# A change to a kernel

A Trainium2 kernel in Tile for eight cores. Each change is traced through the code before it is run; then its result is given, and at the end why.

## The inputs

From the reference program:

~~~python
kernel_name = 'mk_hybrid_d1_jaxref_r4_f88e99'
~~~

The reference program's inputs, by name, type and shape, before any split over the cores:

~~~text
L0_attn_a_x: bfloat16 [8, 1024, 256]
L0_attn_a_ln_w: bfloat16 [256]
L0_attn_a_ln_b: bfloat16 [256]
L0_attn_a_Wq: bfloat16 [256, 256]
L0_attn_a_Wk: bfloat16 [256, 256]
L0_attn_a_Wv: bfloat16 [256, 512]
L0_attn_a_Wg: bfloat16 [256, 512]
L0_attn_a_g_norm_w: bfloat16 [128]
L0_attn_a_Wo: bfloat16 [512, 256]
L0_attn_b_wq: bfloat16 [256, 256]
L0_attn_b_bq: bfloat16 [256]
L0_attn_b_wk: bfloat16 [256, 256]
L0_attn_b_bk: bfloat16 [256]
L0_attn_b_wv: bfloat16 [256, 256]
L0_attn_b_bv: bfloat16 [256]
L0_attn_b_wo: bfloat16 [256, 256]
L0_attn_b_bo: bfloat16 [256]
L0_attn_b_rel_bias: bfloat16 [32, 16]
L0_ffn_W_r: bfloat16 [256, 256]
L0_ffn_W_k: bfloat16 [256, 256]
L0_ffn_W_v: bfloat16 [256, 256]
L0_ffn_mu_r: bfloat16 [256]
L0_ffn_mu_k: bfloat16 [256]
~~~

## The kernel

This version passes the check below.

~~~python
import math
import ml_dtypes
import numpy as np
import concourse.bass as bass
from concourse import mybir
from concourse.libnrt import PhysicalAddress
from concourse.replica_groups import (
    get_dma_mask_from_physical,
    logical_to_physical_core_id,
)
BF = mybir.dt.bfloat16
F32 = mybir.dt.float32
ACT = mybir.ActivationFunctionType
ALU = mybir.AluOpType
EPS = 1e-5
T, D, NB = 1024, 256, 8
bf16 = ml_dtypes.bfloat16
def input_shard_spec():
    return {"L0_attn_a_x": (("core_a", "core_b", "hbm"), None, None)}
def _tables():
    p = np.arange(128)
    t = np.arange(T)
    d = p % 64
    inv = 1.0 / 10000.0 ** (np.arange(0, 64, 2, dtype=np.float64) / 64)
    ang = t[None, :] * inv[d % 32][:, None]
    sign = np.where(d < 32, -1.0, 1.0)[:, None]
    cos, sin = np.cos(ang), np.sin(ang) * sign
    cs = np.zeros((128, NB, 2, 4, 128))
    for s in range(4):
        pair = s % 2
        h = 2 * pair + p // 64
        g = np.log(1.0 - 2.0 ** (-5.0 - h))[:, None] * (t[None, :] + 1)
        w = np.exp(g) * 64**-0.5 if s < 2 else np.exp(-g)
        cs[:, :, 0, s, :] = (cos * w).reshape(128, NB, 128)
        cs[:, :, 1, s, :] = (sin * w).reshape(128, NB, 128)
    ident = np.eye(128)
    flip = np.eye(128)[::-1]
    causal = (p[None, :] >= p[:, None]).astype(np.float64)
    same = (p[:, None] // 32 == p[None, :] // 32).astype(np.float64)
    pick = same * (p[:, None] % 32 < 16) * (p[None, :] % 32 == 16)
    ones = np.ones((128, 1))
    n = np.arange(384) - 127
    bucket = np.where(
        n < 16,
        np.maximum(n, 0),
        np.minimum(
            31,
            16
            + (
                np.log(np.maximum(n, 1).astype(np.float32) / np.float32(16))
                / np.float32(np.log(128 / 16))
                * np.float32(16)
            ).astype(np.int32),
        ),
    )
    oneh = np.zeros((128, 384 + 128))
    oneh[bucket, np.arange(384)] += 1.0
    oneh[31, :384] -= 1.0
    oneh[0, 384:] += 1.0
    oneh[31, 384:] -= 1.0
    const = np.concatenate([ident, causal, flip, same, pick, oneh, ones, (p % 32 == 16).astype(np.float64)[:, None]], axis=1)
    return cs.astype(bf16), const.astype(bf16)
def kernel(tc, ins, outs):
    nc = tc.nc
    v, g, a, pe, sp = nc.vector, nc.gpsimd, nc.scalar, nc.tensor, nc.sync
    out = outs[0]
    cs_np, const_np = _tables()
    cs_d = nc.inline_tensor(cs_np.reshape(128, -1), name="rope_tab")
    const_d = nc.inline_tensor(const_np, name="const_tab")
    NC_ = const_np.shape[1]
    kc_d = nc.dram_tensor("standin_scratch", [4, 128], BF)
    toep_d = nc.dram_tensor("toep_scratch", [16, 384], BF)
    groups = [list(range(8))]
    with (
        tc.sbuf_pool(name="const", bufs=1) as cp,
        tc.sbuf_pool(name="state", bufs=1) as st,
        tc.sbuf_pool(name="ovl", bufs=1) as ov,
        tc.sbuf_pool(name="work", bufs=3) as wk,
        tc.sbuf_pool(name="probs", bufs=4) as pr,
        tc.psum_pool(name="psc", bufs=2) as psc,
        tc.psum_pool(name="pacc", bufs=1) as pacc,
        tc.psum_pool(name="pre", bufs=2) as pre,
        tc.psum_pool(name="pff", bufs=1) as pff,
    ):
        x_all = st.tile([128, NB, D], BF, name="x_all")
        x_in = ins["L0_attn_a_x"][0].rearrange("(n p) d -> p n d", p=128)
        const = cp.tile([128, NC_], BF, name="const")
        cs = ov.tile([128, NB, 2, 4, 128], BF, name="cs", offset=16384)
        cs_src = cs_d[:].rearrange("p (n c s t) -> p n c s t", n=NB, c=2, s=4)
        def wload(name, kt, n, off=None):
            if off is None:
                t_ = cp.tile([128, kt, n], BF, name=name)
            else:
                t_ = ov.tile([128, kt, n], BF, name=name, offset=off)
            sp.dma_start(t_[:], ins[name].rearrange("(k p) n -> p k n", p=128))
            return t_
        vrow = ov.tile([16, 128], BF, name="vrow", offset=7168)
        brow = ov.tile([8, 4, 32], BF, name="brow", offset=7424)
        g.memset(brow[:], 0.0)
        relb = cp.tile([128, 16], BF, name="relb")
        g.memset(relb[:], 0.0)
        sp.dma_start(x_all[:, 0:2], x_in[:, 0:2])
        sp.dma_start(const[:, 0:256], const_d[:, 0:256])
        wq = wload("L0_attn_a_Wq", 2, 256)
        wk_ = wload("L0_attn_a_Wk", 2, 256)
        vecs = [("L0_attn_a_ln_w", 2), ("L0_attn_a_ln_b", 2), ("L0_ffn_mu_r", 2), ("L0_ffn_mu_k", 2), ("L0_attn_a_g_norm_w", 1)]
        row = 0
        for nm, k in vecs:
            sp.dma_start(vrow[row:row + k, :], ins[nm].rearrange("(k p) -> k p", p=128))
            row += k
        sp.dma_start(cs[:, 0], cs_src[:, 0])
        wv = wload("L0_attn_a_Wv", 2, 512)
        wg = wload("L0_attn_a_Wg", 2, 512)
        sp.dma_start(cs[:, 1], cs_src[:, 1])
        raw = {}
        def rload(i, nm):
            raw[nm] = wload(nm, 2, 256, off=1024 * i)
        sp.dma_start(const[:, 256:NC_], const_d[:, 256:NC_])
        sp.dma_start(relb[0:32, :], ins["L0_attn_b_rel_bias"][:, :])
        rload(0, "L0_ffn_W_r")
        rload(1, "L0_ffn_W_k")
        rload(2, "L0_ffn_W_v")
        wo_r = wload("L0_attn_a_Wo", 4, 256)
        rload(3, "L0_attn_b_wk")
        rload(4, "L0_attn_b_wq")
        for i, nm in enumerate(["L0_attn_b_bq", "L0_attn_b_bk"]):
            sp.dma_start(brow[4 * i:4 * i + 4, :, 0:16], ins[nm].rearrange("(g r i) -> g r i", g=4, r=4))
        sp.dma_start(x_all[:, 2:8], x_in[:, 2:8])
        sp.dma_start(cs[:, 2:4], cs_src[:, 2:4])
        rload(5, "L0_attn_b_wv")
        bvb = cp.tile([128, 256], BF, name="bvb")
        bob = cp.tile([128, 256], BF, name="bob")
        sp.dma_start(bvb[:], ins["L0_attn_b_bv"][:].partition_broadcast(128))
        sp.dma_start(bob[:], ins["L0_attn_b_bo"][:].partition_broadcast(128))
        rload(6, "L0_attn_b_wo")
        sp.dma_start(cs[:, 4:8], cs_src[:, 4:8])
        ident = const[:, 0:128]
        causal = const[:, 128:256]
        flip = const[:, 256:384]
        same = const[:, 384:512]
        pick = const[:, 512:640]
        oneh = const[:, 640:1024]
        oneh0 = const[:, 1024:1152]
        onec = const[:, 1152:1153]
        wqr = cp.tile([128, 2, 256], BF, name="wqr")
        wkr = cp.tile([128, 2, 256], BF, name="wkr")
        for src, dst, cp_ in ((wq, wqr, a.copy), (wk_, wkr, g.tensor_copy)):
            sv = src[:].rearrange("p k (h e) -> p (k h) e", e=64)
            dv = dst[:].rearrange("p k (h e) -> p (k h) e", e=64)
            cp_(dv[:, :, 0:32], sv[:, :, 32:64])
            cp_(dv[:, :, 32:64], sv[:, :, 0:32])
        psw = pacc.tile([128, 16], BF, name="ps_vecs", tag="acc")
        pe.transpose(psw[:, 0:9], vrow[0:9, :], ident[0:9, 0:9])
        vf = cp.tile([128, 16], F32, name="vf")
        v.tensor_copy(vf[:, 0:9], psw[:, 0:9])
        lnwf, lnbf, gnwf = vf[:, 0:2], vf[:, 2:4], vf[:, 8:9]
        muf = vf[:, 4:8]
        nmuf = vf[:, 9:13]
        wo_s = wo_r
        bqk = cp.tile([128, 8], BF, name="bqk")
        def setup_scales():
            v.tensor_scalar(nmuf, muf, -1.0, 1.0, ALU.mult, ALU.add)
            v.tensor_scalar(wo_s[:], wo_r[:], gnwf, 0.5, ALU.mult, ALU.mult)
        def setup_bqk():
            ps = pacc.tile([128, 8], BF, name="ps_bqk", tag="acc")
            pe.transpose(ps[:], brow[:].rearrange("g r i -> g (r i)"), ident[0:8, 0:8])
            v.tensor_copy(bqk[:], ps[:])
        def wtrans(nm, key):
            ps = pacc.tile([128, 4, 128], BF, name="ps_tr", tag="acc")
            r_ = raw[nm]
            for kt in range(2):
                for dt_ in range(2):
                    pe.transpose(ps[:, kt * 2 + dt_, :], r_[:, dt_, kt * 128:kt * 128 + 128], ident)
            return ps
        def wplain(nm, scale=None):
            ps = wtrans(nm, nm)
            t_ = cp.tile([128, 2, 256], BF, name="T" + nm)
            src = ps[:].rearrange("p (k d) e -> p k (d e)", k=2)
            if scale is None:
                v.tensor_copy(t_[:], src)
            else:
                v.tensor_scalar(t_[:], src, scale, None, ALU.mult)
            return t_
        def wslot(nm):
            ps = wtrans(nm, nm)
            t_ = cp.tile([128, 2, 16, 32], BF, name="S" + nm)
            v.memset(t_[:].rearrange("p k h e -> p (k h e)").bitcast(F32), 0.0)
            v.tensor_copy(t_[:, :, :, 0:16], ps[:].rearrange("p (k d) (h e) -> p k (d h) e", k=2, e=16))
            return t_
        def setup_standin():
            sqw = wk.tile([128, 2, 512], BF, name="sqw", bufs=1)
            wf = W["bk"][:].rearrange("p k h e -> p k (h e)")
            a.activation(sqw[:], wf, ACT.Square)
            ps = pacc.tile([128, 4], F32, name="ps_kn", tag="acc")
            for gi in range(4):
                for kt in range(2):
                    pe.matmul(ps[:, gi:gi + 1], lhsT=sqw[:, kt, gi * 128:gi * 128 + 128], rhs=onec, start=(kt == 0), stop=(kt == 1))
            bsq = wk.tile([128, 4], F32, name="bsq", bufs=1)
            v.tensor_tensor(bsq[:], bqk[:, 4:8], bqk[:, 4:8], ALU.mult)
            nsq = wk.tile([128, 4], BF, name="nsq", bufs=1)
            v.tensor_tensor(nsq[:], ps[:], bsq[:], ALU.add)
            ps2 = pacc.tile([128, 4], F32, name="ps_kn2", tag="acc")
            pe.matmul(ps2[:], lhsT=same, rhs=nsq[:], start=True, stop=True)
            yield
            ks = wk.tile([128, 4], F32, name="ks", bufs=1)
            v.tensor_copy(ks[:], ps2[:])
            kr_ = wk.tile([128, 4], F32, name="krms", bufs=1)
            g.tensor_tensor(kr_[:], ks[:], phalf[:], ALU.pow)
            kb_ = wk.tile([128, 4], BF, name="krmsb", bufs=1)
            v.tensor_scalar(kb_[:], kr_[:], -2.3 / 3.19, None, ALU.mult)
            v.tensor_tensor(Wc[:], pick.unsqueeze(1).to_broadcast([128, 4, 128]), kb_[:].unsqueeze(2).to_broadcast([128, 4, 128]), ALU.mult)
            kcol = wk.tile([128, 4], BF, name="kcol", bufs=1)
            v.tensor_scalar(kcol[:], kr_[:], 1.15 / 3.19, None, ALU.mult)
            yield
            pst = pacc.tile([4, 128], BF, name="ps_kc", tag="acc")
            pe.transpose(pst[:], kcol[:], ident)
            krow = wk.tile([4, 128], BF, name="krow", bufs=1)
            v.tensor_copy(krow[:], pst[:])
            sp.dma_start(kc_d[:], krow[:])
            kbc = wk.tile([128, 16], BF, name="kbc", bufs=1)
            kcv = kc_d[:].rearrange("g (r i) -> (g r) i", i=32)[:, 0]
            sp.dma_start(kbc[:], kcv.partition_broadcast(128))
            wsum = wk.tile([128, 2, 16], F32, name="wsum", bufs=1)
            v.tensor_reduce(wsum[:], W["bq"][:, :, :, 0:16], axis=mybir.AxisListType.X, op=ALU.add)
            v.tensor_tensor(W["bq"][:, :, :, 16], wsum[:], kbc[:].unsqueeze(1).to_broadcast([128, 2, 16]), ALU.mult)
            v.tensor_tensor(bqk[:, 4:8], bqk[:, 4:8], onerow[:], ALU.add)
        def wshift(nm, m):
            ps = wtrans(nm, nm)
            ta = cp.tile([128, 2, 256], BF, name="A" + nm)
            tb_ = cp.tile([128, 2, 256], BF, name="B" + nm)
            src = ps[:].rearrange("p (k d) e -> p k (d e)", k=2)
            for kt in range(2):
                v.tensor_scalar(ta[:, kt], src[:, kt], muf[:, m * 2 + kt:m * 2 + kt + 1], None, ALU.mult)
                v.tensor_scalar(tb_[:, kt], src[:, kt], nmuf[:, m * 2 + kt:m * 2 + kt + 1], None, ALU.mult)
            return ta, tb_
        nhalf = cp.tile([128, 4], F32, name="nhalf")
        v.memset(nhalf[:], -0.5)
        phalf = cp.tile([128, 4], F32, name="phalf")
        v.memset(phalf[:], 0.5)
        Wc = cp.tile([128, 4, 128], BF, name="Wc")
        onerow = cp.tile([128, 4], BF, name="onerow")
        pickrow = const[:, 1153:1154]
        v.tensor_copy(onerow[:], pickrow.to_broadcast([128, 4]))
        ET = cp.tile([128, 16, 2, 128], BF, name="ET")
        e0 = cp.tile([128, 16], BF, name="e0")
        def setup_bias():
            psv = pacc.tile([16, 384], F32, name="ps_vec", tag="acc")
            pe.matmul(psv[:], lhsT=relb[:], rhs=oneh, start=True, stop=True)
            vec = wk.tile([16, 384], BF, name="vec", bufs=1)
            a.activation(vec[:], psv[:], ACT.Exp)
            sp.dma_start(toep_d[:], vec[:])
            rev = ov.tile([128, 16, 256], BF, name="rev", offset=8192)
            td = toep_d[:]
            sp.dma_start(rev[:], bass.AP(tensor=td.tensor, offset=0, ap=[[1, 128], [384, 16], [1, 256]]))
            return rev
        def flip_bias(rev):
            for i in range(8):
                psf = pacc.tile([128, 2, 2, 128], F32, name="ps_flip", tag="acc")
                pe.matmul(psf[:].rearrange("p a b c -> p (a b c)"), lhsT=flip, rhs=rev[:, 2 * i:2 * i + 2, :].rearrange("p a b -> p (a b)"), start=True, stop=True)
                for j in range(2):
                    (a.copy if j else v.tensor_copy)(ET[:, 2 * i:2 * i + 2, j, :], psf[:, :, 1 - j, :])
                yield
            ps0 = pacc.tile([128, 16], F32, name="ps_e0", tag="acc")
            pe.matmul(ps0[:], lhsT=oneh0, rhs=relb[:], start=True, stop=True)
            a.activation(e0[:], ps0[:], ACT.Exp)
            yield
        xlT = [st.tile([128, 2, 1 + T], BF, name=f"xlT{i}") for i in range(2)]
        for t_ in xlT:
            g.memset(t_[:, :, 0:1], 0.0)
        KT = st.tile([128, 4, T], BF, name="KT")
        Qc = st.tile([128, 4, T], BF, name="Qc")
        Qr = [st.tile([128, 16, 128], BF, name=f"Qr{i}") for i in range(2)]
        for i, t_ in enumerate(Qr):
            (v if i % 2 else g).memset(t_[:].rearrange("p h t -> p (h t)").bitcast(F32), 0.0)
        accS = st.tile([128, NB, 272], F32, name="accS")
        Vp = st.tile([128, NB, 16, 17], BF, name="Vp")
        Vf = st.tile([128, NB, 16, 17], BF, name="Vf")
        S32 = st.tile([128, 2, 128], F32, name="S32")
        Sb = [st.tile([128, 2, 128], BF, name=f"Sb{i}") for i in range(2)]
        qm = [st.tile([128, 2, 2, 128], BF, name=f"qm{i}") for i in range(2)]
        for t_ in qm:
            g.memset(t_[:], 0.0)
        g.memset(Vp[:, :, :, 16:17], 1.0)
        yout = st.tile([128, NB, D], BF, name="yout")
        def ln_stats(src):
            st6 = wk.tile([128, 6], F32, name="st6")
            mv = wk.tile([128, 2], F32, name="mv")
            v.bn_stats(st6[:], src)
            v.bn_aggr(mv[:], st6[:])
            return mv
        def norm_T(src, k):
            st6 = wk.tile([128, 2, 6], F32, name="st6p")
            mv = wk.tile([128, 2, 2], F32, name="mvp")
            for i in range(k):
                v.bn_stats(st6[:, i], src[:, i])
            for i in range(k):
                v.bn_aggr(mv[:, i], st6[:, i])
            ve = wk.tile([128, 2], F32, name="vep")
            r_ = wk.tile([128, 2], F32, name="rrp")
            v.tensor_scalar(ve[:, 0:k], mv[:, 0:k, 1], EPS, None, ALU.add)
            g.tensor_tensor(r_[:, 0:k], ve[:, 0:k], nhalf[:, 0:k], ALU.pow)
            xn = wk.tile([128, 2, 256], BF, name="xn", bufs=2)
            ps = pff.tile([128, 2, 2, 128], BF, name="ps_nT", tag="ps")
            for i in range(k):
                v.tensor_scalar(xn[:, i], src[:, i], mv[:, i, 0:1], r_[:, i:i + 1], ALU.subtract, ALU.mult)
                for kt in range(2):
                    pe.transpose(ps[:, kt, i, :], xn[:, i, kt * 128:kt * 128 + 128], ident)
            return ps
        x2b = st.tile([128, NB, D], F32, name="x2b")
        shift = st.tile([128, NB], F32, name="shift")
        def retention(n, x1):
            xt = x_all[:, n, :]
            early = n < 4
            mv = ln_stats(xt)
            ve = wk.tile([128, 2], F32, name="ve2")
            rr = wk.tile([128, 2], F32, name="rr2")
            v.tensor_scalar(ve[:, 0:1], mv[:, 1:2], EPS, None, ALU.add)
            v.tensor_scalar(ve[:, 1:2], mv[:, 1:2], 1.0 + EPS, EPS * EPS, ALU.mult, ALU.add)
            g.tensor_tensor(rr[:], ve[:], nhalf[:, 0:2], ALU.pow)
            nn = wk.tile([128, 256], BF, name="nn")
            v.tensor_scalar(nn[:], xt, mv[:, 0:1], rr[:, 1:2], ALU.subtract, ALU.mult)
            psn = pre.tile([128, 2, 128], BF, name="ps_nn", tag="ps")
            for kt in range(2):
                pe.transpose(psn[:, kt, :], nn[:, kt * 128:kt * 128 + 128], ident)
            r1 = wk.tile([128, 1], F32, name="r1")
            v.tensor_scalar(r1[:], rr[:, 0:1], 1.0, None, ALU.add)
            v.tensor_tensor(shift[:, n:n + 1], mv[:, 0:1], rr[:, 0:1], ALU.mult)
            nT = wk.tile([128, 2, 128], BF, name="nT")
            for kt in range(2):
                a.activation(nT[:, kt, :], psn[:, kt, :], ACT.Identity, bias=lnbf[:, kt:kt + 1], scale=lnwf[:, kt:kt + 1])
            yield
            if early:
                psqr = psc.tile([128, 2, 4, 128], F32, name="ps_q", tag="s")
                psq, psr = psqr[:, 0], psqr[:, 1]
            else:
                psq = pre.tile([128, 4, 128], F32, name="ps_q", tag="ps")[:]
                psr = pre.tile([128, 4, 128], F32, name="ps_r", tag="ps")[:]
            for ps, w0, w1 in ((psq, wq, wk_), (psr, wqr, wkr)):
                for s in range(4):
                    w = w0 if s < 2 else w1
                    for kt in range(2):
                        pe.matmul(ps[:, s, :], lhsT=w[:, kt, (s % 2) * 128:(s % 2) * 128 + 128], rhs=nT[:, kt, :], start=(kt == 0), stop=(kt == 1))
            rcs = wk.tile([128, 2, 4, 128], BF, name="rcs", bufs=2)
            rc, rs = rcs[:, 0], rcs[:, 1]
            if early:
                a.copy(rcs[:].rearrange("p a b c -> p (a b c)"), psqr[:].rearrange("p a b c -> p (a b c)"))
                v.tensor_tensor(rcs[:], rcs[:], cs[:, n], ALU.mult)
            else:
                v.tensor_tensor(rc[:], psq, cs[:, n, 0], ALU.mult)
                v.tensor_tensor(rs[:], psr, cs[:, n, 1], ALU.mult)
            kT = wk.tile([128, 2, 128], BF, name="kT")
            v.tensor_tensor(kT[:], rc[:, 2:4], rs[:, 2:4], ALU.add)
            qmt = qm[n % 2]
            v.tensor_tensor(qmt[0:64, :, 0, :], rc[0:64, 0:2], rs[0:64, 0:2], ALU.add)
            v.tensor_tensor(qmt[64:128, :, 1, :], rc[64:128, 0:2], rs[64:128, 0:2], ALU.add)
            yield
            if early:
                psvg = psc.tile([128, 2, 512], F32, name="ps_vg", tag="s")
                psv, psg = psvg[:, 0], psvg[:, 1]
            else:
                psv = pre.tile([128, 512], F32, name="ps_v", tag="ps")[:]
                psg = pre.tile([128, 512], F32, name="ps_g", tag="ps")[:]
            for kt in range(2):
                pe.matmul(psv, lhsT=nT[:, kt, :], rhs=wv[:, kt, :], start=(kt == 0), stop=(kt == 1))
            vb = wk.tile([128, 512], BF, name="vb")
            a.copy(vb[:], psv)
            for kt in range(2):
                pe.matmul(psg, lhsT=nT[:, kt, :], rhs=wg[:, kt, :], start=(kt == 0), stop=(kt == 1))
            tg = wk.tile([128, 512], BF, name="tg")
            a.activation(tg[:], psg, ACT.Tanh, scale=0.5)
            sg = tg
            v.scalar_tensor_tensor(sg[:], tg[:], 1.0, psg, ALU.add, ALU.mult)
            yield
            if n < NB - 1:
                psk = pre.tile([128, 2, 128], BF, name="ps_k", tag="ps")
                for pair in range(2):
                    pe.transpose(psk[:, pair, :], kT[:, pair, :], ident)
                kt_ = wk.tile([128, 2, 128], BF, name="ktok")
                v.tensor_copy(kt_[:], psk[:])
                psm = pre.tile([128, 2, 128], F32, name="ps_m", tag="ps")
                for h_ in range(4):
                    o_ = 64 * (h_ % 2)
                    pe.matmul(psm[o_:o_ + 64, h_ // 2, :], lhsT=kt_[:, h_ // 2, o_:o_ + 64], rhs=vb[:, h_ * 128:h_ * 128 + 128], start=True, stop=True)
                if n == 0:
                    v.tensor_copy(S32[:], psm[:])
                else:
                    v.tensor_tensor(S32[:], psm[:], S32[:], ALU.add)
                a.copy(Sb[(n + 1) % 2][:], S32[:])
            yield
            psa = pre.tile([128, 4, 128], F32, name="ps_a", tag="ps")
            for pair in range(2):
                pe.matmul(psa[:, 2 * pair:2 * pair + 2, :].rearrange("p a b -> p (a b)"), lhsT=kT[:, pair, :], rhs=qmt[:, pair].rearrange("p a b -> p (a b)"), start=True, stop=True)
            am = wk.tile([128, 4, 128], BF, name="am")
            v.tensor_tensor(am[:], psa[:], causal.unsqueeze(1).to_broadcast([128, 4, 128]), ALU.mult)
            pso = pre.tile([128, 4, 128], F32, name="ps_o", tag="ps")
            for h_ in range(4):
                pe.matmul(pso[:, h_, :], lhsT=am[:, h_, :], rhs=vb[:, h_ * 128:h_ * 128 + 128], start=True, stop=(n == 0))
                if n > 0:
                    pe.matmul(pso[:, h_, :], lhsT=qmt[:, h_ // 2, h_ % 2, :], rhs=Sb[n % 2][:, h_ // 2, :], start=False, stop=True)
            yield
            ss = wk.tile([128, 4], F32, name="ss")
            sq = wk.tile([128, 512], BF, name="sq", bufs=1)
            for h_ in range(4):
                a.activation(sq[:, h_ * 128:h_ * 128 + 128], pso[:, h_, :], ACT.Square, scale=128.0**-0.5, accum_out=ss[:, h_:h_ + 1])
            sse = wk.tile([128, 4], F32, name="sse")
            ro = wk.tile([128, 4], F32, name="ro")
            v.tensor_scalar(sse[:], ss[:], EPS, None, ALU.add)
            g.tensor_tensor(ro[:], sse[:], nhalf[:], ALU.pow)
            og = wk.tile([128, 4, 128], BF, name="og")
            v.tensor_tensor(og[:].rearrange("p a b -> p (a b)"), pso[:].rearrange("p a b -> p (a b)"), sg[:], ALU.mult)
            ogn = og
            g.tensor_tensor(ogn[:], og[:], ro[:].unsqueeze(2).to_broadcast([128, 4, 128]), ALU.mult)
            yield
            pst = pre.tile([128, 4, 128], BF, name="ps_ot", tag="ps")
            for h_ in range(4):
                pe.transpose(pst[:, h_, :], ogn[:, h_, :], ident)
            oT = wk.tile([128, 4, 128], BF, name="oT")
            (a.copy if early else v.tensor_copy)(oT[:], pst[:])
            yield
            psy = pre.tile([128, 256], F32, name="ps_y", tag="ps")
            for h_ in range(4):
                pe.matmul(psy[:], lhsT=oT[:, h_, :], rhs=wo_s[:, h_, :], start=(h_ == 0), stop=(h_ == 3))
            v.scalar_tensor_tensor(x1, xt, r1[:, 0:1], psy[:], ALU.mult, ALU.add)
            yield
        def ffn(n, k, xin, which, dst):
            ps = norm_T(xin, k)
            xT = xlT[which]
            lo = n * 128
            v.tensor_copy(xT[:, :, 1 + lo:1 + lo + k * 128].rearrange("p a (b t) -> p a b t", t=128), ps[:, :, 0:k])
            yield
            psr = pff.tile([128, 2, 256], F32, name="ps_r", tag="ps")
            for i in range(k):
                for j, (w, o_) in enumerate(((W["ra"], 1), (W["rb"], 0))):
                    for kt in range(2):
                        b0 = lo + o_ + i * 128
                        pe.matmul(psr[:, i], lhsT=xT[:, kt, b0:b0 + 128], rhs=w[:, kt, :], start=(j == 0 and kt == 0), stop=(j == 1 and kt == 1))
            tr = wk.tile([128, 2, 256], BF, name="tr", bufs=2)
            a.activation(tr[:, 0:k], psr[:, 0:k], ACT.Tanh, scale=0.5)
            yield
            psk = pff.tile([128, 2, 256], F32, name="ps_fk", tag="ps")
            kr = wk.tile([128, 2, 256], BF, name="kr", bufs=2)
            kw = k * 128
            for dt_ in range(2):
                for j, (w, o_) in enumerate(((W["ka"], 1), (W["kb"], 0))):
                    for kt in range(2):
                        pe.matmul(psk[:, dt_, 0:kw], lhsT=w[:, kt, dt_ * 128:dt_ * 128 + 128], rhs=xT[:, kt, lo + o_:lo + o_ + kw], start=(j == 0 and kt == 0), stop=(j == 1 and kt == 1))
            a.activation(kr[:, :, 0:kw], psk[:, :, 0:kw], ACT.Relu)
            v.tensor_tensor(kr[:, :, 0:kw], kr[:, :, 0:kw], kr[:, :, 0:kw], ALU.mult)
            yield
            psv = pff.tile([128, 2, 256], F32, name="ps_fv", tag="ps")
            for i in range(k):
                for dt_ in range(2):
                    pe.matmul(psv[:, i], lhsT=kr[:, dt_, i * 128:i * 128 + 128], rhs=W["vt"][:, dt_, :], start=(dt_ == 0), stop=(dt_ == 1))
            y = wk.tile([128, 2, 256], F32, name="y", bufs=1)
            v.scalar_tensor_tensor(y[:, 0:k], tr[:, 0:k], 1.0, psv[:, 0:k], ALU.add, ALU.mult)
            yield
            g.tensor_tensor(dst, y[:, 0:k], xin, ALU.add)
            yield
        def qkv(n, x2):
            ps = norm_T(x2, 2)
            xT = wk.tile([128, 2, 256], BF, name="xbT", bufs=2)
            v.tensor_copy(xT[:], ps[:].rearrange("p a b t -> p a (b t)"))
            yield
            tok = slice(n * 128, n * 128 + 256)
            def proj(ps_, w, half, last):
                for s in range(2):
                    sl = 2 * half + s
                    for kt in range(2):
                        pe.matmul(ps_[:, s, :], lhsT=w[:, kt, sl * 4:sl * 4 + 4, :].rearrange("p h e -> p (h e)"), rhs=xT[:, kt, :], start=(s == 0 and kt == 0), stop=(last and s == 1 and kt == 1), skip_group_check=True)
            for half in range(2):
                h2 = slice(2 * half, 2 * half + 2)
                psk = pff.tile([128, 2, 256], F32, name="ps_bk", tag="ps")
                proj(psk, W["bk"], half, True)
                v.tensor_tensor(KT[:, h2, tok], psk[:], bqk[:, 4 + 2 * half:6 + 2 * half].unsqueeze(2).to_broadcast([128, 2, 256]), ALU.add)
                yield
                psq = pff.tile([128, 2, 256], F32, name="ps_bq", tag="ps")
                proj(psq, W["bq"], half, False)
                qa = wk.tile([128, 2, 256], BF, name="qa", bufs=2)
                a.activation(qa[:], psq[:], ACT.Relu)
                for s in range(2):
                    pe.matmul(psq[:, s, :], lhsT=Wc[:, 2 * half + s, :], rhs=qa[:, s, :], start=False, stop=(s == 1), skip_group_check=True)
                v.tensor_tensor(Qc[:, h2, tok], psq[:], bqk[:, 2 * half:2 * half + 2].unsqueeze(2).to_broadcast([128, 2, 256]), ALU.add)
                yield
            psv = pff.tile([128, 2, 256], F32, name="ps_bv", tag="ps")
            for i in range(2):
                for kt in range(2):
                    pe.matmul(psv[:, i], lhsT=xT[:, kt, i * 128:i * 128 + 128], rhs=W["bv"][:, kt, :], start=(kt == 0), stop=(kt == 1))
            for i in range(2):
                v.tensor_tensor(Vp[:, n + i, :, 0:16], psv[:, i].rearrange("p (h e) -> p h e", e=16), bvb[:].rearrange("p (h e) -> p h e", e=16), ALU.add)
                g.tensor_tensor(Vf[:, n + i], Vp[:, n + i], e0[:].unsqueeze(2).to_broadcast([128, 16, 17]), ALU.mult)
            yield
        nq = [0]
        def load_q(n):
            t_ = Qr[nq[0] % len(Qr)]
            nq[0] += 1
            tv = t_[:].rearrange("p (g r) t -> p g r t", r=4)
            for r in range(4):
                rs_ = slice(32 * r, 32 * r + 32)
                sp.dma_start(tv[rs_, :, r, :], Qc[rs_, :, n * 128:n * 128 + 128])
            return t_
        def wave(J):
            return [(q, [J] if q < 2 * J else list(range(J + 1))) for q in range(2 * J + 2)]
        def group(J, n, kps):
            qt = load_q(n)
            todo = [(kp, hg) for kp in kps for hg in range(4)]
            acc = pacc.tile([128, 512], F32, name="acc")
            held = None
            def pv(kp, hg, p, first, last):
                for i in range(4):
                    h_ = 4 * hg + i
                    for k in range(2):
                        kb = 2 * kp + k
                        vv = Vf if kb > n else Vp
                        pe.matmul(acc[:, h_ * 17:h_ * 17 + 17], lhsT=p[:, i, k, :], rhs=vv[:, kb, h_, :], start=(first and i == 0 and k == 0), stop=(last and i == 3 and k == 1), skip_group_check=True)
            for idx, (kp, hg) in enumerate(todo):
                s = psc.tile([128, 4, 2, 128], F32, name="s")
                for i in range(4):
                    for k in range(2):
                        kb = 2 * kp + k
                        pe.matmul(s[:, i, k, :], lhsT=KT[:, hg, kb * 128:kb * 128 + 128], rhs=qt[:, 4 * hg + i, :], start=True, stop=True, skip_group_check=True)
                p = pr.tile([128, 4, 2, 128], BF, name="p")
                a.activation(p[:].rearrange("p a b c -> p (a b c)"), s[:].rearrange("p a b c -> p (a b c)"), ACT.Exp, scale=0.25)
                hs = slice(4 * hg, 4 * hg + 4)
                if kp == n // 2 and n % 2 == 1:
                    v.tensor_tensor(p[:], p[:], ET[:, hs], ALU.mult)
                elif kp == n // 2:
                    v.tensor_tensor(p[:, :, 0, :], p[:, :, 0, :], ET[:, hs, 1, :], ALU.mult)
                elif n % 2 == 0 and kp == n // 2 - 1:
                    v.tensor_tensor(p[:, :, 1, :], p[:, :, 1, :], ET[:, hs, 0, :], ALU.mult)
                if held is not None:
                    pv(*held, False)
                held = (kp, hg, p, idx == 0)
                yield
            pv(*held, True)
            if n // 2 == J:
                v.tensor_copy(accS[:, n], acc[:, 0:272])
            else:
                v.tensor_tensor(accS[:, n], acc[:, 0:272], accS[:, n], ALU.add)
        def attn_out(n, x3):
            av = accS[:, n].rearrange("p (h e) -> p h e", e=17)
            rl = wk.tile([128, 16], F32, name="rl")
            v.reciprocal(rl[:], av[:, :, 16])
            an = wk.tile([128, 16, 16], BF, name="an")
            v.tensor_tensor(an[:], av[:, :, 0:16], rl[:].unsqueeze(2).to_broadcast([128, 16, 16]), ALU.mult)
            ps = pff.tile([128, 2, 128], BF, name="ps_aT", tag="ps")
            anf = an[:].rearrange("p h e -> p (h e)")
            for kt in range(2):
                pe.transpose(ps[:, kt, :], anf[:, kt * 128:kt * 128 + 128], ident)
            yield
            aT = wk.tile([128, 2, 128], BF, name="aT")
            v.tensor_copy(aT[:], ps[:])
            psy = pff.tile([128, 256], F32, name="ps_ay", tag="ps")
            for kt in range(2):
                pe.matmul(psy[:], lhsT=aT[:, kt, :], rhs=W["bo"][:, kt, :], start=(kt == 0), stop=(kt == 1))
            v.scalar_tensor_tensor(x3, psy[:], shift[:, n:n + 1], x2b[:, n, :], ALU.subtract, ALU.add)
            yield
        W = {}
        def prepare():
            setup_scales()
            W["rev"] = setup_bias()
            yield
            W["ra"], W["rb"] = wshift("L0_ffn_W_r", 0)
            yield
            W["ka"], W["kb"] = wshift("L0_ffn_W_k", 1)
            yield
            W["vt"] = wplain("L0_ffn_W_v", 0.5)
            yield
            W["bq"] = wslot("L0_attn_b_wq")
            yield
            W["bk"] = wslot("L0_attn_b_wk")
            setup_bqk()
            yield
            yield from setup_standin()
            W["bv"] = wplain("L0_attn_b_wv")
            yield
            W["bo"] = wplain("L0_attn_b_wo")
            yield
        x1s = {}
        def pair_tile(J, what):
            if (J, what) not in x1s:
                x1s[J, what] = wk.tile([128, 2, 256], F32, name=what, bufs=1 if what == "x2" else 2)
            return x1s[J, what]
        def layer1(n):
            yield from retention(n, pair_tile(n // 2, "x1")[:, n % 2])
        def second(J):
            n = 2 * J
            x2 = pair_tile(J, "x2")[:]
            yield from ffn(n, 2, pair_tile(J, "x1")[:], 0, x2)
            g.tensor_tensor(x2b[:, n:n + 2, :], x2, bob[:].unsqueeze(1).to_broadcast([128, 2, 256]), ALU.add)
            yield from qkv(n, x2)
        def lockstep(x_, y_, lag):
            for _ in range(lag):
                next(x_, None)
                yield
            live = [x_, y_]
            while live:
                for f in list(live):
                    if next(f, live) is live:
                        live.remove(f)
                    yield
        def alternate(*streams):
            live = list(streams)
            while live:
                for f in list(live):
                    if next(f, live) is live:
                        live.remove(f)
                    yield
        def first(J):
            return lockstep(layer1(2 * J), layer1(2 * J + 1), 2)
        def attention(J):
            for q, kps in wave(J):
                yield from group(J, q, kps)
        def tail(n):
            x3 = pair_tile(n // 2, "x3")
            yield from attn_out(n, x3[:, n % 2])
            if n >= 6:
                yield from ffn(n, 1, x3[:, n % 2:n % 2 + 1], 1, yout[:, n:n + 1, :])
            elif n % 2:
                yield from ffn(n - 1, 2, x3[:], 1, yout[:, n - 1:n + 1, :])
        def together(main, back, per):
            due = 0.0
            for _ in main:
                due += per
                while due >= 1.0:
                    due -= 1.0
                    next(back, None)
            for _ in back:
                pass
        f0 = first(0)
        for _ in range(7):
            next(f0)
        for _ in alternate(f0, prepare()):
            pass
        for _ in alternate(second(0), first(1), flip_bias(W["rev"])):
            pass
        for J in range(3):
            chunks = sum(4 * len(k) for _, k in wave(J))
            back = alternate(second(J + 1), first(J + 2)) if J < 2 else second(J + 1)
            together(attention(J), back, (36.0 if J < 2 else 14.0) / chunks)
        recv = ov.tile([128, 8, NB, D], BF, name="recv", offset=0)
        PIECE = 2
        out_v = out.rearrange("b (n p) d -> b p n d", p=128)
        with tc.collective(replica_groups=groups, shared_outs=[recv[:]], sems=NB // PIECE) as cc:
            def send(n):
                n0 = n - PIECE + 1
                sp.dma_start(out_v[0, :, n0:n + 1], yout[:, n0:n + 1, :])
                sem = cc.sems[n // PIECE]
                for arm in tc.SwitchCoreId([mybir.EngineType.Pool, mybir.EngineType.SP], n=128):
                    rank = arm.logical % 8
                    if rank == 0:
                        total = 0
                        for r in range(1, 8):
                            src_phys = logical_to_physical_core_id(arm.logical + r, arm.node_id_4)
                            total += bin(get_dma_mask_from_physical(src_phys, arm.pa.phys)).count("1")
                        cc.wait_entry_barrier(synchronizes=[recv[:]])
                        cc.wait_inc(sem, total, acquire=[recv[:, :, n0:n + 1, :]])
                        for r in range(1, 8):
                            sp.dma_start(out_v[r, :, n0:n + 1], recv[:, r, n0:n + 1, :])
                    else:
                        dst_phys = logical_to_physical_core_id(arm.logical - rank, arm.node_id_4)
                        pa = PhysicalAddress.from_phys(dst_phys)
                        cc.remote_dma(recv[:, rank, n0:n + 1, :], yout[:, n0:n + 1, :], remote_sem=sem, pid=pa.pnc, routing_id=pa.rid, dma_engine_mask=get_dma_mask_from_physical(arm.pa.phys, dst_phys))
            def ending(n):
                yield from tail(n)
                if n % PIECE == PIECE - 1:
                    send(n)
            back = iter(())
            for q, kps in wave(3):
                together(group(3, q, kps), back, 2.0 if len(kps) == 1 else 0.6)
                back = ending(q)
            for _ in back:
                pass
~~~

## The check

Each version is built for the chip and then run in the instruction-level simulator with its race detector on. The run must end, and the outputs must be finite and agree with the reference within bounds. A version can fail by a data race, a semaphore race, a deadlock, NaN or inf, wrong values, a read of memory that it has not written, or a refusal by the build. The simulator fills memory that was never written with NaN and refuses most reads of bytes that still belong to an earlier tile. Tile gives a tile its slot at its first write; tiles of one tag take their slots in the order in which the code first writes them, while other ready work may be reordered; a deadlock over slots is found when the kernel is built.

## Change 1, to the kernel above

~~~diff
--- before.py
+++ after.py
@@ -36,7 +36,7 @@
     ident = np.eye(128)
     flip = np.eye(128)[::-1]
     causal = (p[None, :] >= p[:, None]).astype(np.float64)
-    same = (p[:, None] // 32 == p[None, :] // 32).astype(np.float64)
+    same = (p[:, None] // 32 == p[None, :] // 32) * (p[:, None] % 32 < 16).astype(np.float64)
     pick = same * (p[:, None] % 32 < 16) * (p[None, :] % 32 == 16)
     ones = np.ones((128, 1))
     n = np.arange(384) - 127
@@ -58,7 +58,7 @@
     oneh[31, :384] -= 1.0
     oneh[0, 384:] += 1.0
     oneh[31, 384:] -= 1.0
-    const = np.concatenate([ident, causal, flip, same, pick, oneh, ones, (p % 32 == 16).astype(np.float64)[:, None]], axis=1)
+    const = np.concatenate([ident, causal, flip, same, pick, oneh, ones, np.ones((128, 4))], axis=1)
     return cs.astype(bf16), const.astype(bf16)
 def kernel(tc, ins, outs):
     nc = tc.nc
@@ -95,7 +95,7 @@
             sp.dma_start(t_[:], ins[name].rearrange("(k p) n -> p k n", p=128))
             return t_
         vrow = ov.tile([16, 128], BF, name="vrow", offset=7168)
-        brow = ov.tile([8, 4, 32], BF, name="brow", offset=7424)
+        brow = cp.tile([128, 4, 32], BF, name="brow")
         g.memset(brow[:], 0.0)
         relb = cp.tile([128, 16], BF, name="relb")
         g.memset(relb[:], 0.0)
@@ -125,6 +125,7 @@
         rload(4, "L0_attn_b_wq")
         for i, nm in enumerate(["L0_attn_b_bq", "L0_attn_b_bk"]):
             sp.dma_start(brow[4 * i:4 * i + 4, :, 0:16], ins[nm].rearrange("(g r i) -> g r i", g=4, r=4))
+        sp.dma_start(brow[4:8, :, 16], const_d[4:8, 1153:1157])
         sp.dma_start(x_all[:, 2:8], x_in[:, 2:8])
         sp.dma_start(cs[:, 2:4], cs_src[:, 2:4])
         rload(5, "L0_attn_b_wv")
@@ -163,7 +164,7 @@
             v.tensor_scalar(wo_s[:], wo_r[:], gnwf, 0.5, ALU.mult, ALU.mult)
         def setup_bqk():
             ps = pacc.tile([128, 8], BF, name="ps_bqk", tag="acc")
-            pe.transpose(ps[:], brow[:].rearrange("g r i -> g (r i)"), ident[0:8, 0:8])
+            pe.transpose(ps[:], brow[0:8].rearrange("g r i -> g (r i)"), ident[0:8, 0:8])
             v.tensor_copy(bqk[:], ps[:])
         def wtrans(nm, key):
             ps = pacc.tile([128, 4, 128], BF, name="ps_tr", tag="acc")
@@ -177,7 +178,7 @@
             t_ = cp.tile([128, 2, 256], BF, name="T" + nm)
             src = ps[:].rearrange("p (k d) e -> p k (d e)", k=2)
             if scale is None:
-                v.tensor_copy(t_[:], src)
+                a.copy(t_[:], src)
             else:
                 v.tensor_scalar(t_[:], src, scale, None, ALU.mult)
             return t_
@@ -185,7 +186,7 @@
             ps = wtrans(nm, nm)
             t_ = cp.tile([128, 2, 16, 32], BF, name="S" + nm)
             v.memset(t_[:].rearrange("p k h e -> p (k h e)").bitcast(F32), 0.0)
-            v.tensor_copy(t_[:, :, :, 0:16], ps[:].rearrange("p (k d) (h e) -> p k (d h) e", k=2, e=16))
+            a.copy(t_[:, :, :, 0:16], ps[:].rearrange("p (k d) (h e) -> p k (d h) e", k=2, e=16))
             return t_
         def setup_standin():
             sqw = wk.tile([128, 2, 512], BF, name="sqw", bufs=1)
@@ -223,7 +224,6 @@
             wsum = wk.tile([128, 2, 16], F32, name="wsum", bufs=1)
             v.tensor_reduce(wsum[:], W["bq"][:, :, :, 0:16], axis=mybir.AxisListType.X, op=ALU.add)
             v.tensor_tensor(W["bq"][:, :, :, 16], wsum[:], kbc[:].unsqueeze(1).to_broadcast([128, 2, 16]), ALU.mult)
-            v.tensor_tensor(bqk[:, 4:8], bqk[:, 4:8], onerow[:], ALU.add)
         def wshift(nm, m):
             ps = wtrans(nm, nm)
             ta = cp.tile([128, 2, 256], BF, name="A" + nm)
@@ -238,9 +238,6 @@
         phalf = cp.tile([128, 4], F32, name="phalf")
         v.memset(phalf[:], 0.5)
         Wc = cp.tile([128, 4, 128], BF, name="Wc")
-        onerow = cp.tile([128, 4], BF, name="onerow")
-        pickrow = const[:, 1153:1154]
-        v.tensor_copy(onerow[:], pickrow.to_broadcast([128, 4]))
         ET = cp.tile([128, 16, 2, 128], BF, name="ET")
         e0 = cp.tile([128, 16], BF, name="e0")
         def setup_bias():
@@ -258,7 +255,7 @@
                 psf = pacc.tile([128, 2, 2, 128], F32, name="ps_flip", tag="acc")
                 pe.matmul(psf[:].rearrange("p a b c -> p (a b c)"), lhsT=flip, rhs=rev[:, 2 * i:2 * i + 2, :].rearrange("p a b -> p (a b)"), start=True, stop=True)
                 for j in range(2):
-                    (a.copy if j else v.tensor_copy)(ET[:, 2 * i:2 * i + 2, j, :], psf[:, :, 1 - j, :])
+                    a.copy(ET[:, 2 * i:2 * i + 2, j, :], psf[:, :, 1 - j, :])
                 yield
             ps0 = pacc.tile([128, 16], F32, name="ps_e0", tag="acc")
             pe.matmul(ps0[:], lhsT=oneh0, rhs=relb[:], start=True, stop=True)
@@ -452,9 +449,9 @@
                 for dt_ in range(2):
                     pe.matmul(psv[:, i], lhsT=kr[:, dt_, i * 128:i * 128 + 128], rhs=W["vt"][:, dt_, :], start=(dt_ == 0), stop=(dt_ == 1))
             y = wk.tile([128, 2, 256], F32, name="y", bufs=1)
-            v.scalar_tensor_tensor(y[:, 0:k], tr[:, 0:k], 1.0, psv[:, 0:k], ALU.add, ALU.mult)
-            yield
-            g.tensor_tensor(dst, y[:, 0:k], xin, ALU.add)
+            for i in range(k):
+                v.scalar_tensor_tensor(y[:, i], tr[:, i], 1.0, psv[:, i], ALU.add, ALU.mult)
+                g.tensor_tensor(dst[:, i], y[:, i], xin[:, i], ALU.add)
             yield
         def qkv(n, x2):
             ps = norm_T(x2, 2)
@@ -462,24 +459,30 @@
             v.tensor_copy(xT[:], ps[:].rearrange("p a b t -> p a (b t)"))
             yield
             tok = slice(n * 128, n * 128 + 256)
-            def proj(ps_, w, half, last):
+            copy = a.copy if n < 4 else v.tensor_copy
+            def bias(ps_, i, s, last):
+                pe.matmul(ps_[:, s, :], lhsT=brow[:].rearrange("g r i -> g (r i)"), rhs=ident[:, i:i + 1].to_broadcast([128, 256]), start=False, stop=last, skip_group_check=True)
+            def proj(ps_, w, half):
                 for s in range(2):
                     sl = 2 * half + s
                     for kt in range(2):
-                        pe.matmul(ps_[:, s, :], lhsT=w[:, kt, sl * 4:sl * 4 + 4, :].rearrange("p h e -> p (h e)"), rhs=xT[:, kt, :], start=(s == 0 and kt == 0), stop=(last and s == 1 and kt == 1), skip_group_check=True)
+                        pe.matmul(ps_[:, s, :], lhsT=w[:, kt, sl * 4:sl * 4 + 4, :].rearrange("p h e -> p (h e)"), rhs=xT[:, kt, :], start=(s == 0 and kt == 0), stop=False, skip_group_check=True)
             for half in range(2):
                 h2 = slice(2 * half, 2 * half + 2)
                 psk = pff.tile([128, 2, 256], F32, name="ps_bk", tag="ps")
-                proj(psk, W["bk"], half, True)
-                v.tensor_tensor(KT[:, h2, tok], psk[:], bqk[:, 4 + 2 * half:6 + 2 * half].unsqueeze(2).to_broadcast([128, 2, 256]), ALU.add)
+                proj(psk, W["bk"], half)
+                for s in range(2):
+                    bias(psk, 4 + 2 * half + s, s, s == 1)
+                copy(KT[:, h2, tok], psk[:])
                 yield
                 psq = pff.tile([128, 2, 256], F32, name="ps_bq", tag="ps")
-                proj(psq, W["bq"], half, False)
+                proj(psq, W["bq"], half)
                 qa = wk.tile([128, 2, 256], BF, name="qa", bufs=2)
                 a.activation(qa[:], psq[:], ACT.Relu)
                 for s in range(2):
-                    pe.matmul(psq[:, s, :], lhsT=Wc[:, 2 * half + s, :], rhs=qa[:, s, :], start=False, stop=(s == 1), skip_group_check=True)
-                v.tensor_tensor(Qc[:, h2, tok], psq[:], bqk[:, 2 * half:2 * half + 2].unsqueeze(2).to_broadcast([128, 2, 256]), ALU.add)
+                    pe.matmul(psq[:, s, :], lhsT=Wc[:, 2 * half + s, :], rhs=qa[:, s, :], start=False, stop=False, skip_group_check=True)
+                    bias(psq, 2 * half + s, s, s == 1)
+                copy(Qc[:, h2, tok], psq[:])
                 yield
             psv = pff.tile([128, 2, 256], F32, name="ps_bv", tag="ps")
             for i in range(2):
@@ -586,8 +589,8 @@
             n = 2 * J
             x2 = pair_tile(J, "x2")[:]
             yield from ffn(n, 2, pair_tile(J, "x1")[:], 0, x2)
+            yield from qkv(n, x2)
             g.tensor_tensor(x2b[:, n:n + 2, :], x2, bob[:].unsqueeze(1).to_broadcast([128, 2, 256]), ALU.add)
-            yield from qkv(n, x2)
         def lockstep(x_, y_, lag):
             for _ in range(lag):
                 next(x_, None)
@@ -599,12 +602,14 @@
                         live.remove(f)
                     yield
         def alternate(*streams):
-            live = list(streams)
+            live = [t_ if isinstance(t_, tuple) else (t_, 1) for t_ in streams]
             while live:
                 for f in list(live):
-                    if next(f, live) is live:
-                        live.remove(f)
-                    yield
+                    for _ in range(f[1]):
+                        if next(f[0], live) is live:
+                            live.remove(f)
+                            break
+                        yield
         def first(J):
             return lockstep(layer1(2 * J), layer1(2 * J + 1), 2)
         def attention(J):
@@ -631,11 +636,11 @@
             next(f0)
         for _ in alternate(f0, prepare()):
             pass
-        for _ in alternate(second(0), first(1), flip_bias(W["rev"])):
+        for _ in alternate((second(0), 2), first(1), flip_bias(W["rev"])):
             pass
         for J in range(3):
             chunks = sum(4 * len(k) for _, k in wave(J))
-            back = alternate(second(J + 1), first(J + 2)) if J < 2 else second(J + 1)
+            back = alternate((second(J + 1), 2), first(J + 2)) if J < 2 else second(J + 1)
             together(attention(J), back, (36.0 if J < 2 else 14.0) / chunks)
         recv = ov.tile([128, 8, NB, D], BF, name="recv", offset=0)
         PIECE = 2
~~~

### Trace

1. Hunks in order.
- `same`: rows with p % 32 >= 16 become zero. `pick` is derived from it.
- `const`: the last column becomes four columns of ones, 1153:1157, so NC_ = 1157.
- `brow`: from `ov` at 7424, 8 partitions, to `cp`, 128 partitions, 256 bytes per partition.
- A new DMA writes `brow[4:8, :, 16]`.
- `setup_bqk` transposes `brow[0:8]`.
- `wplain`, `wslot` and `flip_bias`: evacuations move to `a.copy`, PSUM tag "acc".
- `onerow`, `pickrow` and the add into `bqk[:, 4:8]` go.
- `ffn`: the y and dst work is per i, and one yield is removed.
- `qkv`: the bias comes from matmuls into `psk`/`psq` (tag "ps" of `pff`), evacuated by `copy`.
- `second`: the `x2b` add moves after `qkv`.
- `alternate`: takes (stream, steps) tuples. `second(0)` and `second(J + 1)` get 2 steps a round.

2. Constants. The widths are 5·128 = 640, `oneh` 512 to 1152, `ones` at 1152, then 1153:1157. The slice `const_d[4:8, 1153:1157]` is [4, 4], and so is `brow[4:8, :, 16]`. `onec = const[:, 1152:1153]` keeps its place. The DMA touches column 16 only, while the bias loads fill 0:16, and the `g.memset` comes first in the code. All of these are accesses to one tracked tile. The shapes and values hold.

3. Does the 1 at slot 16 spoil the norm in `setup_standin`? `bqk[:, 4:8]` now holds 1 at p % 32 = 16, so `bsq` and `nsq` do too. In `pe.matmul(ps2[:], lhsT=same, rhs=nsq[:]...)` the contraction runs over the rows of `same`, and these are zero for p % 32 >= 16. Slots 16..31 of `W["bk"]` are zero, so the old sum had no other term there. All columns of `same` remain, so `ks` is the old value. `pick` already had the factor p % 32 < 16, so it is unchanged.

4. Bias matmul. Its output [m, t] is the sum over p of brow[p, m]·ident[p, i], which is brow[i, m]. For K, i = 4 + 2·half + s selects rows 4..7, the `bk` rows with the 1 at slot 16; for Q, i = 2·half + s selects rows 0..3. These equal the removed `bqk` columns and the removed `onerow` add. All 128 rows of `brow` are zeroed by the memset, so the full contraction reads written bytes. With the full partition range, operands start at partition 0.

5. Accumulation flags. `psk` is 2·256·4 = 2048 bytes, one bank. `start` is set only at s = 0, kt = 0; the Trainium skill's PSUM page says this clears the bits of the whole bank, after which other columns overwrite on their first matmul and add later. The s = 1 columns therefore overwrite, then accumulate, and the bias matmuls add with start=False. The Relu read of `psq` still precedes the bias, as before. That page permits a synchronised mid-group read, and Tile orders it. `copy` is ScalarE or VectorE; both may read PSUM.

6. Overlay memory. `recv` covers 0..32768 of `ov`. `brow` has left that range, and `qkv` reads it from `cp` at its own address. `bqk` is written in `setup_bqk` and read only in `setup_standin`. The growth is 256 bytes, so no space sum is needed.

7. `ffn` per i: `psv[:, i]`, `y[:, i]`, `dst[:, i]` and `xin[:, i]` are all [128, 256]. In the tail with k = 1, `yout[:, n:n+1, :][:, 0]` is valid. `g.tensor_tensor` reads SBUF only. `y` (bufs=1) is released after its last add.

8. `x2b` after `qkv`: `second(J)` is drained by `alternate` and `together` before `attn_out` reads `x2b`. `x2` (bufs=1) is next written by a later `second`, whose trace starts only after the earlier one ends. This closes.

9. `alternate`: does the new pacing keep every producer ahead of its consumer in the code's order? A tuple runs f[1] steps in its turn. For `alternate((second(0), 2), first(1), flip_bias(W["rev"]))`, a round is two steps of `second(0)`, one of `first(1)`, one of `flip_bias`. The `W` entries are complete, since `prepare` is drained first. `ET` is read only in `group`, after this loop. The remaining product of `flip_bias` is `e0`.

10. `e0` is declared by `e0 = cp.tile([128, 16], BF, name="e0")` with no memset. Its only writer is `a.activation(e0[:], ps0[:], ACT.Exp)` in `flip_bias`, after the `for i in range(8)` loop with a yield in each trip. Steps 1 to 8 are flips; the write is in step 9. Its reader is `g.tensor_tensor(Vf[:, n + i], Vp[:, n + i], e0[:]...)` in the last segment of `qkv`.

11. Steps of `second(0)`:
- 1: norm_T and xT
- 2: tr
- 3: kr
- 4: psv, y and dst
- 5: norm_T and xbT
- 6 to 9: K and Q for the two halves
- 10: Vp, and Vf with `e0`
- 11: `x2b`, then the end

Before the change `ffn` had five yields, so the read came in step 11 at one step a round: round 11, after the write in round 9.

12. After the change, rounds 1, 2, 3, 4 and 5 run steps 1-2, 3-4, 5-6, 7-8 and 9-10 of `second(0)`. The `e0` read is traced in round 5, when `flip_bias` has made four steps. Round 9 issues the write. Could Tile reorder the write ahead? Its dependencies come from access history in trace order, so a later write is a write after this read and waits for it. Nothing can supply the earlier value: `e0` has no write at that point, and Tile gives a tile its slot only at its first write.

13. Consequence: the first read of `e0` is of memory never written. If it ran, the fill would be NaN, reaching `Vf[:, 0:2]` and, through `pv` with kb > n, the accumulators. The read itself comes before any such NaN.

14. The later rounds `alternate((second(J + 1), 2), first(J + 2))` have no such pair: `e0` is written by then, and `first` supplies `x1` of a later pair only. `x1` of J + 1 is already traced in the preceding stage.

15. Weighing: the bias matmuls, the mask and the moved `x2b` hold. The doubled pace of `second(0)` is a fault fixed by the code's own order, so it occurs on every schedule: `e0` is read in round 5 and first written in round 9. The forecast is a failure by a read of unwritten memory; NaN is the alternative only if the read were let through.

Verdict before the run: it reads memory that it has not written, or goes out of bounds (chance of passing: 3 in 100).

### Result

The version read memory that it had not written, or went out of bounds.

~~~text
concourse.bass_interp.WorkerFailure: Worker process crashed during simulation: 1 (exit code 1), 2 (exit code 1), 3 (exit code 1), 4 (exit code 1), 5 (exit code 1), 6 (exit code 1), 7 (exit code 1), 8 (exit code 1)
Worker 1 raised RuntimeError: Attempt to read data for sbuf tensor e0_191 (id: 34) accessed memory that's uninitialized
(The other workers' errors are in this exception's `raised`, and on stderr.)
~~~

## Trying a fix

Steps 10 to 13 found this fault: the message's `e0_191` is the tile `e0`, read in round 5 and written in round 9. The repair makes `e0` the first segment of `flip_bias`, keeping the doubled pace; `ET`, its other product, is read only after the loop.

~~~diff
--- before.py
+++ after.py
@@ -252,4 +252,8 @@
             return rev
         def flip_bias(rev):
+            ps0 = pacc.tile([128, 16], F32, name="ps_e0", tag="acc")
+            pe.matmul(ps0[:], lhsT=oneh0, rhs=relb[:], start=True, stop=True)
+            a.activation(e0[:], ps0[:], ACT.Exp)
+            yield
             for i in range(8):
                 psf = pacc.tile([128, 2, 2, 128], F32, name="ps_flip", tag="acc")
@@ -258,8 +262,4 @@
                     a.copy(ET[:, 2 * i:2 * i + 2, j, :], psf[:, :, 1 - j, :])
                 yield
-            ps0 = pacc.tile([128, 16], F32, name="ps_e0", tag="acc")
-            pe.matmul(ps0[:], lhsT=oneh0, rhs=relb[:], start=True, stop=True)
-            a.activation(e0[:], ps0[:], ACT.Exp)
-            yield
         xlT = [st.tile([128, 2, 1 + T], BF, name=f"xlT{i}") for i in range(2)]
         for t_ in xlT:
~~~

`e0` is now written in round 1 and read in round 5, so Tile sees a read after a write. `flip_bias` keeps nine segments, the same tiles and the same sums; `ps0` only takes the single "acc" slot before the flips, with inputs loaded earlier. No space is added. The remaining risk is a fault in the bias matmuls or the moved `x2b` add that the crash hid, which looks small. Chance of passing: 92 in 100.

The patched version passed the check.

The pass confirms that with `e0` written first the read is served. The patch cures the fault in the simulator (the patched version was not run on a chip) and keeps the whole change; only the flips now follow `ps0` in the "acc" slot. The order still rests on pacing, round 1 against round 5. `setup_bias`, drained with `prepare()` before `second(0)` starts, would remove that reliance. No run tested a hunk alone.

## Why change 1 failed

Tile takes dependencies in traced order, a rule of the language: a write traced after a read waits for that read and cannot feed it. Before the change nothing but the pacing of the streams put the `Exp` ahead of the `Vf` multiply, by two rounds.

On a chip (not run) the multiply would take leftover bytes, and `pv` would use `Vf` block 1 for query block 0, so that output would be wrong.

The trace in hindsight. The forecast was right, and by the true cause. Steps 10 to 12 decided it, and a recount agrees with their rounds. The doubled pace is enough alone: with the removed yield put back, the read would be step 11, in round 6, still ahead of the write.

Step 6 is false in one number: "The growth is 256 bytes". `brow` adds 256, `const` three columns or 6, and the removed `onerow` takes away 8: 254 before padding. Nothing turned on it.

The patched version keeps every hunk of the change and passes, so in the simulator the bias matmuls, the masked `same` and the moved `x2b` hold together. No second fault showed.

To carry over. When interleaved generator streams are re-paced or lose a yield, recount for each value shared between streams the round of its first write and of its first read. Tile takes dependencies in traced order, so a producer traced later cannot feed an earlier reader.
